# A change to a kernel

A Trainium2 kernel in raw Bass. Each change is traced through the code before it is run; then its result is given, and at the end why.

## The inputs

From the reference program:

~~~python
kernel_name = 'mk_decoder_preln_d1_seqx_r4_7cb0f6'
~~~

The reference program's inputs, by name, type and shape:

~~~text
x: float32 [2, 1024, 256]
ctx_768: float32 [2, 77, 192]
L0_attn_Wq: float32 [256, 256]
L0_attn_bq: float32 [256]
L0_attn_Wk: float32 [256, 256]
L0_attn_bk: float32 [256]
L0_attn_Wv: float32 [256, 256]
L0_attn_bv: float32 [256]
L0_attn_Wo: float32 [256, 256]
L0_attn_bo: float32 [256]
L0_attn_Wrf: float32 [1, 16, 16, 64]
L0_xattn_Wq: float32 [256, 256]
L0_xattn_bq: float32 [256]
L0_xattn_Wk: float32 [192, 256]
L0_xattn_bk: float32 [256]
L0_xattn_Wv: float32 [192, 256]
L0_xattn_bv: float32 [256]
L0_xattn_Wo: float32 [256, 256]
L0_xattn_bo: float32 [256]
L0_ffn_w_q: float32 [256, 512]
L0_ffn_w_k: float32 [256, 512]
L0_ffn_w_gate: float32 [256, 64]
L0_ffn_value_experts: float32 [8, 8, 256, 64]
L0_ffn_output_experts: float32 [8, 8, 64, 256]
~~~

## The kernel

This version passes the check below. Parts that the changes do not touch are left out, as marked.

~~~python
import concourse.bass as bass
from concourse import mybir
from contextlib import ExitStack
def decoder_layer(nc: bass.Bass, d, out: bass.AP):
    fp32 = mybir.dt.float32
    fp32r = mybir.dt.float32r
    bf16 = mybir.dt.bfloat16
    u32 = mybir.dt.uint32
    ALU = mybir.AluOpType
    ACT = mybir.ActivationFunctionType
    AX = mybir.AxisListType
    ACROSS_MAX = bass.bass_isa.ReduceOp.max
    P = 128
    B, S, D = d["x"].shape
    TT = S // P
    CH = 512
    NC = S // CH
    TC = CH // P
    DA = D // P
    HALF = P // 2
    H1, HD1, NF = 16, 16, 64
    V1W = HD1 + 1
    PAIRS1 = H1 // 2
    WIN = 3 * 2 * V1W
    FIRST_SUMS = H1 // 2 + 2
    EPS_LN = 1e-5
    H2, HD2 = 8, 32
    DCP, SKV = d["ctxT"].shape[0], d["ctxT"].shape[2] // B
# ... lines 29 to 37 left out
    PAIRS3 = H3 // 2
    SCALE3 = float(HD3) ** -0.5
    HK = H3 * HD3
    G = H3 * E3
    BLOCKS = [(c, j) for c in range(NC) for j in range(TC * (c + 1))]
    NB = len(BLOCKS)
    NEP = E3 * PAIRS3
    RING = 3
    SLOTS = 2
    MASKS = 4
    FOLD = S // P
    SUMMED = [(0, 0), (0, 1), (0, 2), (1, 0), (1, 1), (1, 2), (0, 3), (1, 3)]
    SUMMED += [(e, p) for e in range(2, E3) for p in range(PAIRS3)]
    STEP_OF = {at: n for n, at in enumerate(SUMMED)}
    GW = G + H3
    ctx = ExitStack()
    with ctx:
        def sb(name, shape, dt=fp32):
            return ctx.enter_context(nc.sbuf_tensor(name, shape, dt))
        X = sb("X", [P, B, TT, D])
# ... lines 58 to 89 left out
        REGION = 15636
        region = sb("region", [P, REGION])
        at = [0]
        def view(words):
            v = region[:, at[0]:at[0] + words]
            at[0] += words
            assert at[0] <= REGION, at
            return v
# ... lines 98 to 130 left out
        PT = view(RING * 2 * CH).rearrange("p (n h s) -> p n h s", n=RING, h=2)
        after = at[0]
# ... lines 133 to 150 left out
        k_hi, k_lo, q_hi, q_lo = ([sb(f"{n}{i}", [P, S], fp32r) for i in range(2)]
                                  for n in ("k_hi", "k_lo", "q_hi", "q_lo"))
        o_lo = lambda p: (wide_hi, wide_lo)[p // 2][:, p % 2, :]
        gb = sb("gb", [P, S])
        hot_T = gb[0:G, :].bitcast(bf16)[:, 0:S]
        gate_T = gb[G:GW, :]
        hot_rows = nc.dram_tensor("hot_rows", (B, G, S), bf16, kind="Internal").ap()
        gate_rows = nc.dram_tensor("gate_rows", (B, H3, S), fp32, kind="Internal").ap()
        den_rows = nc.dram_tensor("den_rows", (B, H3, S), fp32, kind="Internal").ap()
        scale_rows = nc.dram_tensor("scale_rows", (B, H3, S), fp32, kind="Internal").ap()
        halves_kept = nc.dram_tensor("halves_kept", (2 * E3, 2, P, 4 * D), fp32, kind="Internal").ap()
        ps = ctx.enter_context(nc.psum_tensor("ps", [P, 8, CH], fp32))
        ROUNDS = [[(1, 0), (5, 1)], [(4, 0)], [(5, 0)], [(6, 0)], [(4, 1), (6, 1)], [(7, 0)], [(7, 1)],
                  [(0, 0), (2, 0)], [(3, 0)]]
        NR = len(ROUNDS)
        PER = dict(
            var_ready=3 * TT, rstd_ready=3 * TT, shift_ready=3 * TT, ve_ready=3 * TT, xn_ready=3 * TT, xnT_ps=3 * TT, xT_ready=3 * TT, bias_added=2 * TT,
            k_ps=2 * NC, k_sb=2 * NC, q_ps=2 * NC, q_sb=2 * NC, v_ps=TT, v_sb=TT, kk_sb=1, kk_ps=1,
            fk_ps=TT, mk_ready=DA * TT, fk_sub=TT, e_ready=TT, ak_top_ready=1, k_max_ready=1, ak_ready=1, w_ready=1, wv_ready=2, v_ones=2,
            n_ps=2, n_sb=1, nT_ps=1, n_blk=6, za_ps=1, n_ready=3,
            f_ps=2 * TT, top_ready=2 * TT * DA, f_sub=2 * TT, f_exp=2 * TT, fT_ps=2 * TT, fT_sb=2 * TT,
            num_ps=2 * TT, cx_ready=2 * TT, cxT_ps=2 * TT, cxT_sb=2 * TT, y_ps=2 * TT,
            q2_ps=2 * NC, q2_sb=2 * NC,
            gate_ps=NC, gate_exp=NC, g_ready=NC, gT_ps=1, gT_a=1,
            val_ps=TT * E3, val_a=TT, val_v=TT * (E3 - 1), v3_ready=TT + 1,
            qk_ps=PAIRS3 * 2 * NC, qk_hi=PAIRS3 * 2 * NC, qk_lo=PAIRS3 * 2 * NC,
            s_ps=PAIRS3 * NR, s_max=PAIRS3 * NR, tile_max=PAIRS3, mxT_ps=PAIRS3, m_row=PAIRS3 * NC,
            st_ps=PAIRS3 * NB, pt_ready=PAIRS3 * NB, av_used=PAIRS3 * NB, added=PAIRS3 * (NB - NC), added_b=NB - NC,
            den_ps=PAIRS3 * NC, den_sb=PAIRS3 * NC, o_sb=PAIRS3 * NC, dc_ready=PAIRS3,
            oT_ready=PAIRS3 * NC, o_round=PAIRS3 * NC, o_lo_ready=PAIRS3 * NC,
            mo_hi_ready=NEP, mo_lo_ready=NEP,
            x_lo=TT, windows_clear=1, piece_hi=2 * E3, piece_lo=2 * E3, mo_used=NEP, bank_full=TC - 1, out_ready=TC,
        )
        sem = {n: ctx.enter_context(nc.semaphore(n)) for n in PER}
        (const_in, cols_in, rows_in, kv_in, side_in, halves_in, wk_in, shift_made, x_next, front_in, later_in, w3_in, expert_in,
         v2_placed, stored, cleared, blocks_clear, casts, w3_hi, w3_lo, c2k_ps, c2v_ps, c2k_sb, c2v_sb, dve_step) = (
            ctx.enter_context(nc.semaphore(n)) for n in (
                "const_in", "cols_in", "rows_in", "kv_in", "side_in", "halves_in", "wk_in", "shift_made", "x_next", "front_in", "later_in",
                "w3_in", "expert_in", "v2_placed", "stored", "cleared", "blocks_clear", "casts", "w3_hi", "w3_lo",
                "c2k_ps", "c2v_ps", "c2k_sb", "c2v_sb", "dve_step"))
        rows_kept, gates_in, den_kept, den_in, scale_kept, gc_in = (
            ctx.enter_context(nc.semaphore(n)) for n in (
                "rows_kept", "gates_in", "den_kept", "den_in", "scale_kept", "gc_in"))
        x_in = [ctx.enter_context(nc.semaphore(f"x_in{i}")) for i in range(TT // 2)]
        mask_in = [ctx.enter_context(nc.semaphore(f"mask_in{i}")) for i in range(MASKS)]
        piece_kept, piece_in, last_in = ([ctx.enter_context(nc.semaphore(f"{n}{i}")) for i in range(SLOTS)]
                                         for n in ("piece_kept", "piece_in", "last_in"))
        block = ctx.enter_context(nc.Block())
        def until(eng, name, b, k):
            if b * PER[name] + k > 0:
                eng.wait_ge(sem[name], b * PER[name] + k)
        SETUP = 1
        LOADS_KV, LOADS_SIDE, LOADS_HALVES, LOADS_FRONT, LOADS_LATER = 3, 1, 8, 3, 4
        N1_RUNS = [(0, 1, 0), (1, PAIRS1 - 1, 2 * V1W), (PAIRS1 - 1, PAIRS1, 4 * V1W)]
        PIECES = 2 * E3
        V2_RUNS = [(h, max(h * SKV, c * P), min((h + 1) * SKV, (c + 1) * P), c)
                   for c in range(K2C) for h in range(FIRST2[c], FIRST2[c] + HEADS2[c])]
        FIRST_OF = [sum(TC * (k + 1) for k in range(c)) for c in range(NC)]
        ENDS = [sum(TC * (k + 1) for k in range(c + 1)) for c in range(NC)]
        RINGED = [u for u in range(NB) if u not in FIRST_OF]
        ORDER = [*range(E3), *range(E3 + SLOTS, PIECES), *range(E3, E3 + SLOTS)]
        PIECES_AT = {(0, 2): 8, (0, 6): 9, (0, 10): 10, (1, 2): 11, (1, 6): 12, (1, 10): 13, (2, 2): 14, (2, 6): 15}
        PARTS = [(p, c) for p in range(PAIRS3) for c in range(NC)]
        ROUND_AT = {(2, 8): 0, (2, 10): 1, (3, 2): 2, (3, 4): 3}
        SCALED_AFTER, NORMALISED_AFTER = 2, 5
        MASKS_AHEAD = SCALED_AFTER + 1
        MASKED_AT = {5: 0, 6: 1}
        STATS_AT = {3 * t + 6: t for t in range(TT)}
        APPLY_AT = {3 * t + 8: t for t in range(TT)}
        TURN_AT = {3 * t + 9: t for t in range(TT)}
        SQUARES_AT = {1: range(0, 2), 2: range(2, 6), 5: range(6, 10), 6: range(10, 14), 7: range(14, 16)}
        QUERIES_AT = {3: (0,), 4: (1,), 7: (2, 3)}
        OFFSET = (0, 10)
        VALUES_AT = OFFSET[1] + TT + 1
        LAST = VALUES_AT + TT
        GATES_AT, GATE_BANK = (VALUES_AT + 2, VALUES_AT + 5), (6, 5)
        PROJECT = [(1, 0), (0, 0), (1, 1), (0, 1)]
        PROJECT_AT = {16: 0, 18: 1, 20: 2, 22: 3}
        ROUNDS_AT = {26: (0, 1), 32: (2, 3), 38: (4, 5), 44: (6, 7), 50: (8,)}
        MAX_ROW_AT = 53
        SUMS_AT = {4: 1, 8: 0}
        ROUND_AHEAD = {3: 1, 5: 3, 7: 5, 9: 7}
        ROUND_BEHIND = {2: 0, 4: 2, 6: 4, 8: 6, 10: 8}
        COMBINED_AT = 6
        NORMALISED_AT = {(2, 0): 0, (3, 0): 1, (3, 9): 2}
        BY_SCALAR = 5
        max_at = lambda t, c: t if t < TC else t + TC * c
        width_of = lambda t, c: min(CH, (t + 1) * P - c * CH)
        def row_bank(b, a, t):
            return 7 if a else 3 if b else 4 + t % 2
        def round_bank(p, m):
            return 4 if p == 0 and m % 2 else 6
        def sums_bank(p, c):
            return 0 if (p, c) == (PAIRS3 - 1, NC - 1) else 4 + c
        def due(s, lag):
            return [(a, s - OFFSET[a] - lag) for a in range(2) if 0 <= s - OFFSET[a] - lag < TT]
        def piece_used(eng, b, q, p=PAIRS3 - 1):
            if q < E3:
                until(eng, "val_ps", b, (q + 1) * TT)
            else:
                until(eng, "mo_used", b, STEP_OF[q - E3, p] + 1)
        def piece_here(eng, b, q, last):
            if b == 0 and q < E3 + SLOTS:
                until(eng, "piece_lo", 0, ORDER.index(q) + 1)
            else:
                fetched = 32 * ((b * PIECES + q - E3 - SLOTS) // SLOTS + 1)
                eng.wait_ge((last_in if last else piece_in)[q % SLOTS], fetched)
        @block.sync
        def _(sp):
            xv = d["x"].rearrange("b (t p) e -> b p t e", p=P)
            ov = out.rearrange("b (t p) e -> b p t e", p=P)
            for i in range(TT // 2):
                sp.dma_start(X[:, 0, 2 * i:2 * i + 2, :], xv[0, :, 2 * i:2 * i + 2, :]).then_inc(x_in[i], 16)
                if i == 0:
                    sp.dma_start(const[:, :], d["const"]).then_inc(const_in, 16)
            for w, n in ((W2k, "W2k"), (W2v, "W2v"), (ctxT, "ctxT")):
                sp.dma_start(w, d[n]).then_inc(kv_in, 16)
            sp.dma_start(WkT[:, :, :], d["WkT"]).then_inc(wk_in, 16)
            sp.dma_start(cols[:, :], d["cols"]).then_inc(cols_in, 16)
            sp.dma_start(bv2, d["bv2"]).then_inc(side_in, 16)
            for i in range(2):
                part = slice(i * HALF, (i + 1) * HALF)
                for k in range(2):
                    to = slice(k * HALF, (k + 1) * HALF)
                    sp.dma_start(side_f[to, 0, i, :], d["const"][part, 0:P]).then_inc(halves_in, 16)
                    sp.dma_start(side_f[to, 1:3, i, :], d["neg_f"][part]).then_inc(halves_in, 16)
            sp.dma_start(rows[:, :, :], d["rows"]).then_inc(rows_in, 16)
            for w, n in ((W0, "W0"), (WvT, "WvT"), (WqT, "WqT")):
                sp.dma_start(w[:, :, :], d[n]).then_inc(front_in, 16)
            for w, n in ((WoT, "WoT"), (W2q, "W2q"), (W2o, "W2o"), (Wg, "Wg")):
                sp.dma_start(w[:, :, :], d[n]).then_inc(later_in, 16)
            sp.dma_start(expert[:, :], d["W3q"]).then_inc(w3_in, 16)
            sp.dma_start(X[:, 1, :, :], xv[1]).then_inc(x_next, 16)
            sp.wait_ge(blocks_clear, 2)
            sp.wait_ge(c2v_sb, B)
            for h, r0, r1, c in V2_RUNS:
                w0 = (h - FIRST2[c]) * V2W
                sp.dma_start(vblk[r0 - c * P:r1 - c * P, :, c, w0:w0 + V2W],
                             v2[r0 - h * SKV:r1 - h * SKV, :, h, :]).then_inc(v2_placed, 16)
            sp.wait_ge(w3_lo, 1)
            sp.dma_start(expert[:, :], d["W3k"]).then_inc(w3_in, 16)
            sp.wait_ge(w3_lo, 2)
            def keep_rows(b):
                until(sp, "gT_a", b, 1)
                sp.dma_start(hot_rows[b], hot_T).then_inc(rows_kept, 16)
                sp.dma_start(gate_rows[b], gate_T).then_inc(rows_kept, 16)
            def fetch_piece(b, q, last):
                cs = slice((PAIRS3 - 1) * D, PAIRS3 * D) if last else slice(0, (PAIRS3 - 1) * D)
                for half, w in enumerate((expert_hi, expert_lo)):
                    sp.dma_start(w[:, q % SLOTS, cs].bitcast(fp32), halves_kept[q, half, :, cs]
                                 ).then_inc((last_in if last else piece_in)[q % SLOTS], 16)
            def fetch_whole(b, q):
                for last in (False, True):
                    fetch_piece(b, q, last)
            def fetch_mask(b, n):
                e, p = SUMMED[n]
                for i in range(2):
                    row = (2 * p + i) * E3 + e
                    sp.dma_start(masks[i * HALF:(i + 1) * HALF, n % MASKS, :],
                                 hot_rows[b, row:row + 1, :].broadcast_to([HALF, S])
                                 ).then_inc(mask_in[n % MASKS], 16)
            def load_piece(k):
                q = ORDER[k]
                sp.dma_start(expert[:, :], d["value_experts" if q < E3 else "output_experts"][:, q % E3, :]
                             ).then_inc(expert_in, 16)
            def keep_piece(k):
                until(sp, "piece_lo", 0, k + 1)
                if k + 1 < PIECES:
                    load_piece(k + 1)
                for half, w in enumerate((expert_hi, expert_lo)):
                    sp.dma_start(halves_kept[ORDER[k], half], w[:, k % SLOTS, :].bitcast(fp32)
                                 ).then_inc(piece_kept[k % SLOTS], 16)
            def spread_sums(b, p):
                until(sp, "den_sb", b, NC * (p + 1))
                for i in range(2):
                    sp.dma_start(den_rows[b, 2 * p + i:2 * p + i + 1, :], den[i * HALF:i * HALF + 1, :]
                                 ).then_inc(den_kept, 16)
                if p == 0:
                    sp.wait_ge(rows_kept, 32 * (b + 1))
                    sp.dma_start(gc, gate_rows[b].rearrange("h (p e) -> p h e", e=FOLD)).then_inc(gc_in, 16)
                sp.wait_ge(den_kept, 32 * (b * PAIRS3 + p + 1))
                sp.dma_start(dc, den_rows[b, 2 * p:2 * p + 2, :].rearrange("h (p e) -> p h e", e=FOLD)
                             ).then_inc(den_in, 16)
            def spread_scales(b, p):
                until(sp, "dc_ready", b, p + 1)
                sp.dma_start(scale_rows[b, 2 * p:2 * p + 2, :].rearrange("h (p e) -> p h e", e=FOLD), dc
                             ).then_inc(scale_kept, 16)
                until(sp, "oT_ready", b, NC * p)
                sp.wait_ge(scale_kept, 16 * (b * PAIRS3 + p + 1))
                for i in range(2):
                    sp.dma_start(gb[i * HALF:(i + 1) * HALF, :],
                                 scale_rows[b, 2 * p + i:2 * p + i + 1, :].broadcast_to([HALF, S])
                                 ).then_inc(gates_in, 16)
# ... lines 344 to 372 left out
                def next_mask(n):
                    until(sp, "mo_lo_ready", b, n + 1)
                    fetch_mask(b, n + MASKS)
# ... lines 376 to 399 left out
        def _(pool):
            cleared_so_far = [0]
            def clear(what, value):
                pool.memset(what, value).then_inc(cleared, 1)
                cleared_so_far[0] += 1
                pool.wait_ge(cleared, cleared_so_far[0])
            clear(minus_half[:, :], -0.5)
            def piece_low(b, q):
                g = b * PIECES + q
                until(pool, "piece_hi", b, q + 1)
                pool.tensor_tensor(expert_lo[:, g % SLOTS, :], expert[:, :],
                                   expert_hi[:, g % SLOTS, :].bitcast(fp32), ALU.subtract
                                   ).then_inc(sem["piece_lo"], 1)
                until(pool, "piece_lo", b, q + 1)
            for b in range(B):
# ... lines 415 to 428 left out
                def add_bias(b, a, t):
                    until(pool, "xn_ready", b, a * TT + t + 1)
                    if b + a + t == 0:
                        pool.wait_ge(rows_in, 16)
                    pool.tensor_tensor(X[:, b, t, :], X[:, b, t, :], rows[:, 1 + a, :],
                                       ALU.add).then_inc(sem["bias_added"], 1)
                    until(pool, "bias_added", b, a * TT + t + 1)
                def norm_step(b, a, s):
                    if s < TT:
                        rstd_of(b, a, s)
                    if s and a < 2:
                        add_bias(b, a, s - 1)
# ... lines 441 to 457 left out
                if b == 0:
                    for t in range(0, TT, 2):
                        rstd_of_two(t)
                    for t in range(TT):
                        add_bias(b, 0, t)
                until(pool, "oT_ready", b, 0)
                pool.memset(N1w, 0.0).then_inc(sem["windows_clear"], 1)
                until(pool, "windows_clear", b, 1)
# ... lines 466 to 491 left out
                def outputs_low(k):
                    p, c = PARTS[k]
                    cs = slice(c * CH, (c + 1) * CH)
                    until(pool, "o_round", b, k + 1)
                    pool.tensor_tensor(o_lo(p)[:, cs], oT[:, p, cs], o_lo(p)[:, cs].bitcast(fp32),
                                       ALU.subtract).then_inc(sem["o_lo_ready"], 1)
                    until(pool, "o_lo_ready", b, k + 1)
                def add_up(p, u):
                    c, j = BLOCKS[u]
                    lo, k = max(0, j - TC * c) * P, p * len(RINGED) + RINGED.index(u)
                    heads = slice(0, 2 if p < PAIRS3 - 1 else 1)
                    until(pool, "pt_ready", b, p * NB + u + 1)
                    if j == 1:
                        until(pool, "av_used", b, p * NB + FIRST_OF[c] + 1)
                    pool.tensor_tensor(acc(c)[:, heads, lo:CH], acc(c)[:, heads, lo:CH],
                                       PT[:, k % RING, heads, lo:CH], ALU.add).then_inc(sem["added"], 1)
                    until(pool, "added", b, k + 1)
                for p in range(PAIRS3):
                    for u in range(NB):
                        if u in RINGED:
                            add_up(p, u)
                        if b == 0 and (p, u) in PIECES_AT:
                            piece_low(b, PIECES_AT[p, u])
                        if (p, u) in ROUND_AT:
                            outputs_low(ROUND_AT[p, u])
                for k in range(len(ROUND_AT), len(PARTS)):
                    outputs_low(k)
                for n in range(NEP):
# ... lines 520 to 524 left out
        def _(act):
            def copy(dst, src, name):
                act.activation(dst, src, ACT.Copy).then_inc(sem[name], 1)
            def norm_apply(b, a, t):
                i, idx = t % 4, a * TT + t
                until(act, "shift_ready", b, idx + 1)
                if idx >= 2:
                    until(act, "xnT_ps", b, idx - 1)
                act.activation(xn[:, t % 2, :], X[:, b, t, :], ACT.Identity, bias=shift[:, i, 0:1],
                               scale=rstd[:, i, 0:1]).then_inc(sem["xn_ready"], 1)
            def norm_evac(b, a, t):
                until(act, "xnT_ps", b, a * TT + t + 1)
                if a == 2:
                    act.activation(wide_hi[:, :, t * P:(t + 1) * P],
                                   ps[:, 7, 0:D].rearrange("p (a s) -> p a s", a=DA), ACT.Copy)
                copy(xT[:, :, t * P:(t + 1) * P],
                     ps[:, row_bank(b, a, t), 0:D].rearrange("p (a s) -> p a s", a=DA), "xT_ready")
            def biased(dst, n, bank, col, ready, name, b):
                c, half = n // 2, n % 2
                until(act, ready, b, n + 1)
                act.activation(dst[:, half, c * CH:(c + 1) * CH], ps[:, bank + n % 2, :], ACT.Identity,
                               bias=cols[:, col + half:col + half + 1]).then_inc(sem[name], 1)
            def piece_high(b, q):
                g = b * PIECES + q
                act.wait_ge(expert_in, 16 * (g + 1))
                if SLOTS <= q < E3 + SLOTS:
                    piece_used(act, b, q - SLOTS)
                if q >= SLOTS:
                    act.wait_ge(piece_kept[q % SLOTS], 32 * (q // SLOTS))
                copy(expert_hi[:, g % SLOTS, :], expert[:, :], "piece_hi")
# ... lines 555 to 574 left out
            for b in range(B):
# ... lines 576 to 595 left out
                def gates(c):
                    until(act, "gate_ps", b, c + 1)
                    act.activation(g3[:, c * TC:(c + 1) * TC].rearrange("p t h e -> p (t h e)"),
                                   ps[:, GATE_BANK[c], 0:TC * G], ACT.Exp, scale=-1.0).then_inc(sem["gate_exp"], 1)
                def features_exp(a, t):
                    wide, scale = (H1 * NF, 1.0) if a == 0 else (K2, SCALE2)
                    until(act, "f_sub", b, a * TT + t + 1)
                    act.activation(phi[:, t % 2, 0:wide], phi[:, t % 2, 0:wide], ACT.Exp,
                                   scale=scale).then_inc(sem["f_exp"], 1)
# ... lines 605 to 644 left out
                def projected_high(p, n):
                    (which, c), i = PROJECT[n], p % 2
                    until(act, "qk_ps", b, p * 2 * NC + n + 1)
                    if p >= 2:
                        until(act, "st_ps", b, (p - 1) * NB)
                    dst = (q_hi, k_hi)[which][i]
                    act.activation(dst[:, c * CH:(c + 1) * CH], ps[:, 6 + n % 2, :], ACT.Copy,
                                   scale=(SCALE3, 1.0)[which]).then_inc(sem["qk_hi"], 1)
                def rounded(k):
                    p, c = PARTS[k]
                    until(act, "oT_ready", b, k + 1)
                    if k == 0:
                        until(act, "qk_ps", b, PAIRS3 * 2 * NC)
                    copy(o_lo(p)[:, c * CH:(c + 1) * CH], oT[:, p, c * CH:(c + 1) * CH], "o_round")
                def weights(p, u):
                    c, j = BLOCKS[u]
                    lo, g = max(0, j - TC * c) * P, p * NB + u
                    until(act, "st_ps", b, g + 1)
                    if j == 0:
                        dst = acc(c)
                        if p:
                            until(act, "den_ps", b, NC * (p - 1) + c + 1)
                    else:
                        k = p * len(RINGED) + RINGED.index(u)
                        dst = PT[:, k % RING]
                        if k >= RING:
                            p0, r0 = divmod(k - RING, len(RINGED))
                            until(act, "av_used", b, p0 * NB + RINGED[r0] + 1)
                            until(act, "added", b, k - RING + 1)
                            if p0 == PAIRS3 - 1:
                                until(act, "added_b", b, r0 + 1)
                    act.activation(dst[:, :, lo:CH], ps[:, 2 * (g % 2):2 * (g % 2) + 2, 0:CH - lo], ACT.Exp
                                   ).then_inc(sem["pt_ready"], 1)
                def outputs(p, c):
                    until(act, "av_used", b, p * NB + ENDS[c])
                    copy(oT[:, p, c * CH:(c + 1) * CH], ps[:, 4 + c, :], "o_sb")
                def sums(p, c):
                    until(act, "den_ps", b, NC * p + c + 1)
                    if c == 0 and p:
                        act.wait_ge(den_kept, 32 * (b * PAIRS3 + p))
                    copy(den[:, c * CH:(c + 1) * CH], ps[:, sums_bank(p, c), :], "den_sb")
                if b == 0:
                    for q in range(SLOTS, SLOTS + 2):
                        piece_high(b, q)
                for n in range(2 * NC):
                    projected_high(0, n)
                if b == 0:
                    for q in range(SLOTS + 2, E3):
                        piece_high(b, q)
                for p in range(PAIRS3):
                    for u in range(NB):
                        weights(p, u)
                        if u == 0:
                            for n in range(2 * NC if p + 1 < PAIRS3 else 0):
                                if p and n == NC:
                                    outputs(p - 1, 1)
                                projected_high(p + 1, n)
                            if p == PAIRS3 - 1:
                                outputs(p - 1, 1)
                        if u == ENDS[0]:
                            outputs(p, 0)
                        if u in SUMS_AT and (p or SUMS_AT[u] == 0):
                            sums(p - SUMS_AT[u], SUMS_AT[u])
                        if b == 0 and (p, u) in PIECES_AT:
                            piece_high(b, PIECES_AT[p, u])
                        if (p, u) in ROUND_AT:
                            rounded(ROUND_AT[p, u])
                for k in range(len(ROUND_AT), NC * (PAIRS3 - 1)):
                    rounded(k)
                outputs(PAIRS3 - 1, 1)
                sums(PAIRS3 - 1, 1)
                for k in range(NC * (PAIRS3 - 1), len(PARTS)):
                    rounded(k)
                for n in range(NEP):
                    if b + 1 < B and n in APPLY_AT:
                        norm_apply(b + 1, 0, APPLY_AT[n])
                    if b + 1 < B and n in TURN_AT:
                        norm_evac(b + 1, 0, TURN_AT[n])
        @block.vector
        def _(dve):
            steps = [0]
            def step(ins):
                steps[0] += 1
                ins.then_inc(dve_step, 1)
                dve.wait_ge(dve_step, steps[0])
            def norm_stats(b, a, t):
                i, idx = t % 4, a * TT + t
                step(dve.bn_stats(st[:, t % 2, :], X[:, b, t, :]))
                if idx >= 4:
                    until(dve, "shift_ready", b, idx - 3)
                dve.bn_aggr(mv[:, i, :], st[:, t % 2, :]).then_inc(sem["var_ready"], 1)
            dve.memset(kblk[:, :, :, :], 0.0).then_inc(blocks_clear, 1)
            dve.memset(vblk[:, :, :, :], 0.0).then_inc(blocks_clear, 1)
            for t in range(TT):
                if t % 2 == 0:
                    dve.wait_ge(x_in[t // 2], 16)
                norm_stats(0, 0, t)
            for t in range(BY_SCALAR, TT):
                until(dve, "shift_ready", 0, t + 1)
                until(dve, "xn_ready", 0, t)
                until(dve, "xnT_ps", 0, t - 1)
                dve.tensor_scalar(xn[:, t % 2, :], X[:, 0, t, :], mv[:, t % 4, 0:1], rstd[:, t % 4, 0:1],
                                  ALU.subtract, ALU.mult).then_inc(sem["xn_ready"], 1)
            dve.wait_ge(const_in, 16)
            dve.wait_ge(side_in, 16 * LOADS_SIDE)
            step(dve.memset(v2[:, :, :, HD2:V2W], 1.0))
            for bb in range(B):
                dve.wait_ge(c2v_ps, B)
                dve.tensor_tensor(v2[:, bb, :, 0:HD2],
                                  ps[0:SKV, 6, bb * D:(bb + 1) * D].rearrange("p (h k) -> p h k", h=H2),
                                  bv2[0:SKV].rearrange("p (h k) -> p h k", h=H2),
                                  ALU.add).then_inc(c2v_sb, 1)
            dve.wait_ge(halves_in, 16 * LOADS_HALVES)
            dve.tensor_copy(side[:, 0:6, :], side_f.rearrange("p w i s -> p (w i) s")).then_inc(casts, 1)
            dve.memset(ones_b, 1.0).then_inc(casts, 1)
            dve.memset(ones_f, 1.0).then_inc(casts, 1)
            dve.scalar_tensor_tensor(minus_tile[:, :], ident[:, 0:TT], -1.0, ident[:, HALF:HALF + TT],
                                     ALU.mult, ALU.subtract).then_inc(casts, 1)
            for b in range(B):
                dve.memset(V1[:, :, :, HD1:V1W], 1.0).then_inc(sem["v_ones"], 1)
                dve.memset(V1_all[:, TT * H1 * V1W:], 1.0).then_inc(sem["v_ones"], 1)
                def key_weights():
                    until(dve, "kk_ps", b, 1)
                    step(dve.scalar_tensor_tensor(ak_all, ps[:, 6, 0:TT * H1], -0.5, mk_all, ALU.mult, ALU.add))
                    dve.tensor_reduce(ak_top, ak.rearrange("p t h -> p h t"), AX.X, ALU.max
                                      ).then_inc(sem["ak_top_ready"], 1)
                for t in range(TT):
                    f = ps[:, 2 - 2 * (t % 2):4 - 2 * (t % 2), :].rearrange("p g (a h f) -> p a g h f", a=DA, f=NF)
                    m4 = mk[:, t, :].rearrange("p (a g h) -> p a g h", a=DA, g=2)
                    e4 = E1[:, t, :].rearrange("p (a g h f) -> p a g h f", a=DA, g=2, f=NF)
                    until(dve, "fk_ps", b, t + 1)
                    for a in range(DA):
                        dve.tensor_reduce(m4[:, a], f[:, a], AX.X, ALU.max).then_inc(sem["mk_ready"], 1)
# ... lines 778 to 820 left out
                def place_sums():
                    until(dve, "nT_ps", b, 1)
                    until(dve, "windows_clear", b, 1)
                    nT = ps[:, 5, :].rearrange("p (k w) -> p k w", w=HALF)
                    for k0, k1, w0 in N1_RUNS:
                        dve.tensor_copy(N1w[0:HALF, k0:k1, w0:w0 + V1W], nT[0:HALF, k0:k1, 0:V1W]
                                        ).then_inc(sem["n_blk"], 1)
                        dve.tensor_copy(N1w[HALF:P, k0:k1, w0 + V1W:w0 + 2 * V1W], nT[HALF:P, k0:k1, V1W:2 * V1W]
                                        ).then_inc(sem["n_blk"], 1)
                for s in range(LAST):
                    if s - 2 in GATES_AT:
                        gates(GATES_AT.index(s - 2))
                    for a, t in due(s, 0):
                        i = t % 2
                        H = (H1, H2)[a]
                        until(dve, "f_ps", b, a * TT + t + 1)
                        F = (NF, SKV)[a]
# ... lines 838 to 858 left out
                    for a, t in due(s, 2):
                        i = t % 2
                        H, HD, W = (H1, HD1, V1W) if a == 0 else (H2, HD2, V2W)
# ... lines 862 to 880 left out
                def projected_low(p, n):
                    (which, c), i = PROJECT[n], p % 2
                    cs, bank = slice(c * CH, (c + 1) * CH), ps[:, 6 + n % 2, :]
                    until(dve, "qk_hi", b, p * 2 * NC + n + 1)
                    if which:
                        last = dve.tensor_tensor(k_lo[i][:, cs], bank, k_hi[i][:, cs].bitcast(fp32), ALU.subtract)
                    else:
                        last = dve.scalar_tensor_tensor(q_lo[i][:, cs], bank, SCALE3, q_hi[i][:, cs].bitcast(fp32),
                                                        ALU.mult, ALU.subtract)
                    last.then_inc(sem["qk_lo"], 1)
                def maximum(p, m):
                    if m == 0:
                        until(dve, "mxT_ps", b, p)
                    if m + p == 0:
                        until(dve, "v3_ready", b, 1)
                    until(dve, "s_ps", b, p * NR + m + 1)
                    from_col, first = 0, round_bank(p, m)
                    for t, c in ROUNDS[m]:
                        w, at = width_of(t, c), max_at(t, c)
                        last = dve.tensor_reduce(mx[:, :, at:at + 1], ps[:, first:first + 2, from_col:from_col + w], AX.X, ALU.max)
                        from_col += w
                    last.then_inc(sem["s_max"], 1)
                    if m == COMBINED_AT:
                        until(dve, "s_max", b, p * NR + m + 1)
                        dve.tensor_tensor(mx[:, :, TC:TT], mx[:, :, TC:TT], mx[:, :, TT:TT + TC], ALU.max
                                          ).then_inc(sem["tile_max"], 1)
                def max_row(p):
                    until(dve, "mxT_ps", b, p + 1)
                    if b + p == 0:
                        dve.wait_ge(casts, 4)
                    if p >= 2:
                        until(dve, "st_ps", b, (p - 1) * NB)
                    for c in range(NC):
                        ts = slice(c * TC, (c + 1) * TC)
                        dve.tensor_tensor(m_rows[:, p % 2, :].rearrange("p (t s) -> p t s", t=TT)[:, ts],
                                          ps[:, 6, 0:P].unsqueeze(1).broadcast_to([P, TC, P]),
                                          minus_tile[:, ts].unsqueeze(2).broadcast_to([P, TC, P]), ALU.mult
                                          ).then_inc(sem["m_row"], 1)
                def scaled(p):
                    dve.wait_ge(den_in, 16 * (b * PAIRS3 + p + 1))
                    step(dve.reciprocal(dc, dc))
                    dve.wait_ge(gc_in, 16 * (b + 1))
                    dve.tensor_tensor(dc, dc, gc[:, 2 * p:2 * p + 2, :], ALU.mult).then_inc(sem["dc_ready"], 1)
                def normalise(p):
                    dve.wait_ge(gates_in, 32 * (b * PAIRS3 + p + 1))
                    for c in range(NC):
                        cs = slice(c * CH, (c + 1) * CH)
                        until(dve, "o_sb", b, NC * p + c + 1)
                        dve.tensor_tensor(oT[:, p, cs], oT[:, p, cs], gb[:, cs], ALU.mult
                                          ).then_inc(sem["oT_ready"], 1)
                def add_up(u):
                    c, j = BLOCKS[u]
                    p, r = PAIRS3 - 1, RINGED.index(u)
                    lo, k = max(0, j - TC * c) * P, p * len(RINGED) + r
                    until(dve, "pt_ready", b, p * NB + u + 1)
                    if j == 1:
                        until(dve, "av_used", b, p * NB + FIRST_OF[c] + 1)
                    if r:
                        until(dve, "added_b", b, r)
                    dve.tensor_tensor(acc(c)[:, 1, lo:CH], acc(c)[:, 1, lo:CH], PT[:, k % RING, 1, lo:CH], ALU.add
                                      ).then_inc(sem["added_b"], 1)
                def masked_high(n):
                    p, i = SUMMED[n][1], n % 2
                    dve.wait_ge(mask_in[n % MASKS], 32 * ((b * NEP + n) // MASKS + 1))
                    if n < 2:
                        until(dve, "st_ps", b, (PAIRS3 - 1 + n) * NB)
                    else:
                        until(dve, "mo_used", b, n - 1)
                    dve.tensor_tensor(k_hi[i][:, :], oT[:, p, :], masks[:, n % MASKS, :], ALU.mult
                                      ).then_inc(sem["mo_hi_ready"], 1)
                def masked_low(n):
                    p, i = SUMMED[n][1], n % 2
                    until(dve, "o_lo_ready", b, NC * (p + 1))
                    dve.tensor_tensor(q_hi[i][:, :], o_lo(p).bitcast(fp32), masks[:, n % MASKS, :], ALU.mult
                                      ).then_inc(sem["mo_lo_ready"], 1)
                for n in range(TT, TT * E3):
                    e, t = n // TT, n % TT
                    until(dve, "val_ps", b, n + 1)
                    if e == 1:
                        until(dve, "val_a", b, t + 1)
                    chosen = hot[:, t, :, e].bitcast(u32)
                    dve.copy_predicated(V3[:, t].rearrange("p (h k) -> p h k", k=HD3),
                                        chosen.unsqueeze(2).broadcast_to([P, H3, HD3]),
                                        ps[:, n % 4, :].rearrange("p (h k) -> p h k", k=HD3)
                                        ).then_inc(sem["val_v"], 1)
                    if n - 1 in PROJECT_AT:
                        projected_low(0, PROJECT_AT[n - 1])
                    for m in ROUNDS_AT.get(n, ()):
                        maximum(0, m)
                    if n == MAX_ROW_AT:
                        max_row(0)
                for p in range(PAIRS3):
                    for u in range(NB):
                        if p + 1 < PAIRS3:
                            if u == 0:
                                if p:
                                    max_row(p)
                                for n in range(2 * NC):
                                    projected_low(p + 1, n)
                            for at in (ROUND_AHEAD, ROUND_BEHIND):
                                if u in at:
                                    maximum(p + 1, at[u])
                        else:
                            if u == 0:
                                max_row(p)
                            if u in RINGED:
                                add_up(u)
                        if p and u == (4 if p == PAIRS3 - 1 else 5):
                            scaled(p - 1)
                        if p == PAIRS3 - 1 and u in MASKED_AT:
                            (masked_high, masked_low)[MASKED_AT[u]](0)
                        if (p, u) in NORMALISED_AT:
                            normalise(NORMALISED_AT[p, u])
                for n in range(NEP):
                    if n:
                        masked_high(n)
                        masked_low(n)
                    if n == SCALED_AFTER:
                        scaled(PAIRS3 - 1)
                    if n == NORMALISED_AFTER:
                        normalise(PAIRS3 - 1)
                        until(dve, "oT_ready", b, len(PARTS))
                    if b + 1 < B and n in STATS_AT:
                        if n == min(STATS_AT):
                            dve.wait_ge(x_next, 16)
                        norm_stats(b + 1, 0, STATS_AT[n])
                for i in range(TC):
                    if i < TC - 1:
                        until(dve, "bank_full", b, i + 1)
                    else:
                        until(dve, "mo_used", b, NEP)
                    dve.tensor_tensor(X[:, b, 2 * i:2 * i + 2, :],
# ... lines 1013 to 1015 left out
        def _(pe):
            mm = pe.matmul
            def norm_transpose(b, a, t):
                idx = a * TT + t
                until(pe, "xn_ready", b, idx + 1)
                until(pe, "xT_ready", b, idx if b + a else idx - 1)
                for h in range(DA):
                    last = pe.transpose(ps[:, row_bank(b, a, t), h * P:(h + 1) * P],
                                        xn[:, t % 2, h * P:(h + 1) * P], ident)
                last.then_inc(sem["xnT_ps"], 1)
# ... lines 1026 to 1044 left out
            def projection(n, bank, w, name):
                c, half = n // 2, n % 2
                for i in range(DA):
                    last = mm(ps[:, bank + n % 2, :], w[:, i, half * P:(half + 1) * P],
                              xT[:, i, c * CH:(c + 1) * CH], start=(i == 0), stop=(i == DA - 1))
                last.then_inc(sem[name], 1)
            def cross_keys(a):
                for i in range(2):
                    last = mm(ps[:, 7, a * B * SKV:(a + 1) * B * SKV], W2k[:, i, a * P:(a + 1) * P], ctxT[:, i, :],
                              start=(i == 0), stop=(i == 1))
                last.then_inc(c2k_ps, 1)
            def cross_values(bb):
                for i in range(2):
                    last = mm(ps[0:SKV, 6, bb * D:(bb + 1) * D], ctxT[:, i, bb * SKV:(bb + 1) * SKV], W2v[:, i, :],
                              start=(i == 0), stop=(i == 1))
                last.then_inc(c2v_ps, 1)
            pe.wait_ge(const_in, 16)
            def key_projection(b, n):
                until(pe, "xT_ready", b, (n // 2 + 1) * TC)
                if n >= 2:
                    until(pe, "k_sb", b, n - 1)
                projection(n, 0, WkT, "k_ps")
            def key_features(b, t):
                until(pe, "k_sb", b, 2 * NC if t else 2)
                if t >= 2:
                    until(pe, "fk_sub", b, t - 1)
                for a in range(DA):
                    for g in range(2):
                        r, wide = slice(g * HALF, (g + 1) * HALF), CH // 2
                        last = mm(ps[:, 2 - 2 * (t % 2) + g, a * wide:(a + 1) * wide],
                                  kqT[r, a, t * P:(t + 1) * P], W0[r, a, g * wide:(g + 1) * wide],
                                  start=True, stop=True)
                last.then_inc(sem["fk_ps"], 1)
# ... lines 1078 to 1093 left out
            for b in range(B):
# ... lines 1095 to 1125 left out
                def gates(c):
                    until(pe, "xT_ready", b, 2 * TT + (c + 1) * TC)
                    until(pe, "cx_ready", b, 2 * TT)
                    if c:
                        until(pe, "var_ready", b, 3 * TT)
                    for t in range(TC):
                        for i in range(DA):
                            last = mm(ps[:, GATE_BANK[c], t * G:t * G + 96],
                                      xT[:, i, (c * TC + t) * P:(c * TC + t + 1) * P], Wg[:, i, :],
                                      start=(t + i == 0), stop=(t == TC - 1 and i == DA - 1), skip_group_check=True)
                    last.then_inc(sem["gate_ps"], 1)
# ... lines 1137 to 1230 left out
                def project(p, n):
                    which, c = PROJECT[n]
                    if n >= 2:
                        until(pe, "qk_lo", b, p * 2 * NC + n - 1)
                    elif p:
                        until(pe, "m_row", b, NC * p)
                    parts = [(w, x, i) for i in range(DA)
                             for w, x in ((W3_hi, wide_hi), (W3_lo, wide_hi), (W3_hi, wide_lo))]
                    for k, (w, x, i) in enumerate(parts):
                        last = mm(ps[:, 6 + n % 2, :], w[:, which, i, p * P:(p + 1) * P], x[:, i, c * CH:(c + 1) * CH],
                                  start=(k == 0), stop=(k == len(parts) - 1))
                    last.then_inc(sem["qk_ps"], 1)
                def half_of(h):
                    return slice(h * HALF, (h + 1) * HALF)
# ... lines 1245 to 1272 left out
                def max_rows(p):
                    until(pe, "tile_max", b, p + 1)
                    until(pe, "s_max", b, (p + 1) * NR)
                    pe.transpose(ps[:, 6, 0:P], mx_all, ident).then_inc(sem["mxT_ps"], 1)
# ... lines 1277 to 1321 left out
                def sums(p, c):
                    until(pe, "added", b, p * len(RINGED) + ENDS[c] - c - 1)
                    if sums_bank(p, c) == 0:
                        until(pe, "pt_ready", b, PAIRS3 * NB)
                    if p == PAIRS3 - 1:
                        until(pe, "added_b", b, ENDS[c] - c - 1)
                    if sums_bank(p, c) == 4 + c:
                        until(pe, "o_sb", b, NC * p + c + 1)
                    for h in range(2):
                        last = mm(ps[half_of(h), sums_bank(p, c), :], ones_f, acc(c)[:, h, :], start=True, stop=True)
                    last.then_inc(sem["den_ps"], 1)
# ... lines 1333 to 1350 left out
                for p in range(PAIRS3):
# ... lines 1352 to 1360 left out
                    for u in range(1, NB - 1, 2):
# ... lines 1362 to 1364 left out
                        transposed(p, u + 1)
                        early = SUMS_AT.get(u + 1) == 1
                        if early and p:
                            sums(p - 1, 1)
                        if more and u + 1 in ROUND_BEHIND:
                            scores(p + 1, ROUND_BEHIND[u + 1])
                        if u + 1 in SUMS_AT and not early:
                            sums(p, 0)
                        weigh(p, u - 1)
# ... lines 1374 to 1384 left out
                    def high(t):
                        for w in (expert_hi, expert_lo):
                            mm(ps[:, 4 + t // 2, t % 2 * D:(t % 2 + 1) * D], k_hi[n % 2][:, t * P:(t + 1) * P],
                               w[:, slot, columns], start=(n == 0 and t % 2 == 0 and w is expert_hi),
                               stop=False, skip_group_check=True)
                    def low(t):
                        return mm(ps[:, 4 + t // 2, t % 2 * D:(t % 2 + 1) * D], q_hi[n % 2][:, t * P:(t + 1) * P],
                                  expert_hi[:, slot, columns], start=False, stop=(n == NEP - 1),
                                  skip_group_check=True)
# ... lines 1394 to 1413 left out
                    last.then_inc(sem["mo_used"], 1)
                    if b + 1 < B and n in TURN_AT:
                        norm_transpose(b + 1, 0, TURN_AT[n])
def kernel(x, ctx_768, L0_attn_Wq, L0_attn_bq, L0_attn_Wk, L0_attn_bk, L0_attn_Wv, L0_attn_bv, L0_attn_Wo,
# ... lines 1418 to 1423 left out
    P = 128
    arr = lambda a: np.asarray(a)
    def halves(w):
        w = arr(w)
        return w.reshape(w.shape[0] // P, P, -1).transpose(1, 0, 2)
    x, c = arr(x), arr(ctx_768)
    B, S, D = x.shape
    DC = c.shape[2]
# ... lines 1432 to 1438 left out
    E, H, _, K = ve.shape
# ... lines 1440 to 1444 left out
    TT = S // P
    const = np.concatenate([
        np.eye(P), np.where(r // NF == k // NF, 1e-6, 0.0),
        (r // HD1 == np.arange(96)[None, :]), (r % (H * E) == np.arange(H * E)[None, :]),
        np.tile(np.arange(E)[None, :], (P, 1))], axis=1).astype(f)
# ... lines 1450 to 1470 left out
    for name, a in data.items():
        a = np.ascontiguousarray(a)
        arrays[f"in_{name}"] = a
        d[name] = nc.dram_tensor(f"in_{name}", a.shape, mybir.dt.from_np(a.dtype), kind="ExternalInput").ap()
    out = nc.dram_tensor("out_0", (B, S, D), mybir.dt.from_np(x.dtype), kind="ExternalOutput").ap()
# ... lines 1476 to 1479 left out
~~~

## The check

Each version is built for the chip and then run in the instruction-level simulator with its race detector on. The run must end, and the outputs must be finite and agree with the reference within bounds. A version can fail by a data race, a semaphore race, a deadlock, NaN or inf, wrong values, a read of memory that it has not written, or a refusal by the build. The simulator fills memory that was never written with NaN and refuses most reads of bytes that still belong to an earlier tile. The race detector takes semaphore waits and drains, with what follows from them, as order. Queue order serves between TensorE's matmuls and transposes, except in the row-tile case below; on another engine it does not order a compute instruction's write after an earlier compute instruction's read, whatever the distance. It also counts as data races, when nothing orders them, two engines on one PSUM bank and 32-partition quadrant, reads included; two matmuls from different row tiles of one tiling mode into one bank and quadrant; and two Pool instructions in which different Q7 cores both read or both write the same 16 partitions, the cores being counted from each operand's start partition. A wait on an engine's compute instruction covers its earlier compute instructions. Most reads of SBUF or PSUM bytes last written under another tensor's name are refused, padding included.

## Change 1, to the kernel above

~~~diff
--- before.py
+++ after.py
@@ -211,10 +211,10 @@
         ORDER = [*range(E3), *range(E3 + SLOTS, PIECES), *range(E3, E3 + SLOTS)]
         PIECES_AT = {(0, 2): 8, (0, 6): 9, (0, 10): 10, (1, 2): 11, (1, 6): 12, (1, 10): 13, (2, 2): 14, (2, 6): 15}
         PARTS = [(p, c) for p in range(PAIRS3) for c in range(NC)]
-        ROUND_AT = {(2, 8): 0, (2, 10): 1, (3, 2): 2, (3, 4): 3}
+        ROUND_AT = {(2, 4): 0, (2, 5): 1, (3, 2): 2, (3, 4): 3}
         SCALED_AFTER, NORMALISED_AFTER = 2, 5
         MASKS_AHEAD = SCALED_AFTER + 1
-        MASKED_AT = {5: 0, 6: 1}
+        MASKED_AT = {2: 0, 3: 1}
         STATS_AT = {3 * t + 6: t for t in range(TT)}
         APPLY_AT = {3 * t + 8: t for t in range(TT)}
         TURN_AT = {3 * t + 9: t for t in range(TT)}
@@ -228,11 +228,11 @@
         PROJECT_AT = {16: 0, 18: 1, 20: 2, 22: 3}
         ROUNDS_AT = {26: (0, 1), 32: (2, 3), 38: (4, 5), 44: (6, 7), 50: (8,)}
         MAX_ROW_AT = 53
-        SUMS_AT = {4: 1, 8: 0}
+        SUMS_AT = {2: 1, 6: 0}
         ROUND_AHEAD = {3: 1, 5: 3, 7: 5, 9: 7}
         ROUND_BEHIND = {2: 0, 4: 2, 6: 4, 8: 6, 10: 8}
         COMBINED_AT = 6
-        NORMALISED_AT = {(2, 0): 0, (3, 0): 1, (3, 9): 2}
+        NORMALISED_AT = {(2, 0): 0, (3, 0): 1, (3, 11): 2}
         BY_SCALAR = 5
         max_at = lambda t, c: t if t < TC else t + TC * c
         width_of = lambda t, c: min(CH, (t + 1) * P - c * CH)
@@ -709,9 +709,9 @@
                             piece_high(b, PIECES_AT[p, u])
                         if (p, u) in ROUND_AT:
                             rounded(ROUND_AT[p, u])
+                outputs(PAIRS3 - 1, 1)
                 for k in range(len(ROUND_AT), NC * (PAIRS3 - 1)):
                     rounded(k)
-                outputs(PAIRS3 - 1, 1)
                 sums(PAIRS3 - 1, 1)
                 for k in range(NC * (PAIRS3 - 1), len(PARTS)):
                     rounded(k)
~~~

### Trace

1. The diff, hunk by hunk.
   - `ROUND_AT`: rounds 0 and 1 move from (2,8),(2,10) to (2,4),(2,5) on Act (`rounded`) and Pool (`outputs_low`). It touches o_lo, `o_round`, `o_lo_ready`.
   - `MASKED_AT`: masked_high(0) and masked_low(0) move from u=5,6 to u=2,3 of the last pair. It touches k_hi[0], q_hi[0], masks slot 0.
   - `SUMS_AT`: sums(p-1,1) moves to u=2 and sums(p,0) to u=6. It touches banks 5 and 4, `den_ps`, `den_sb`.
   - `NORMALISED_AT`: normalise(2) moves from (3,9) to (3,11). It touches oT[:,2], gb.
   - Act: `outputs(PAIRS3 - 1, 1)` now precedes rounded(4) and rounded(5).

2. Counts: two chunks give NB=12, FIRST_OF=[0,4], ENDS=[4,12] and ten ringed blocks. PIECES ends at 16, so E3=8. `NC * (PAIRS3 - 1)` and the o_lo layout fit PAIRS3=4.

3. Does rounded(0) at (2,4) write wide_hi too early? It waits `qk_ps` 16, which Act already met in projected_high(3,3) at (2,0). It also waits `oT_ready` 1, from normalise(0) on Vector at (2,0). That needs scaled(0) at (1,5) and den_sb 2, now given at (1,2). Pool waits `o_round` 1 and 2. No cycle shows in the printed lines.

4. Sums: PE handles u+1=2, then 6. sums(p-1,1) writes bank 5 after `o_sb` 2(p-1)+2, which Act gives at (p,0). sums(p,0) waits added 10p+3 and o_sb 2p+1. outputs(p,0) runs on Act at u=4, before Act's sums at u=6. For p=1 the acc(1) rewrite at u=4 waits den_ps 2, issued at u+1=2. Bank 5 is read by Act at (p,2), before weights(p,4) in Act order. The waits inside `weigh` are left out.

5. Act sums(1,0) at (1,6) waits den_kept 32, from spread_sums(0), which needs den_sb 2 from (1,2). Piece 12 comes after it on Act at the same u. SP's interleaving of pieces and sums is left out, so no cycle can be claimed.

6. masked_high(0) at (3,2): does it overwrite k_hi[0] while read? `st_ps` 36 covers pair 2. oT[:,0] is covered since normalise(1) at (3,0) waited on gates_in, whose spread_scales(1) waited `oT_ready` 2. masked_low(0) needs o_lo_ready 2, given by Pool at (2,5). Where SP first fetches mask 0 is left out.

7. normalise(2) at (3,11): scaled(2) at (3,4) feeds spread_scales(2), so gates_in 96 (b=0) arrives. gb is not rewritten until `oT_ready` 6. No deadlock shows in the printed lines; add_up(11) precedes it.

8. Who orders its write of oT[:,2] before the next Vector read? SUMMED[2]=(0,2), so masked_high(2) reads oT[:,2,:]. Its waits are mask_in[2] and `until(dve, "mo_used", b, n - 1)`, that is mo_used 1.
   - Before the change, add_up(11) waited added_b 9, given by add_up(10), which followed normalise(2) on Vector. A wait on an engine's compute instruction covers its earlier compute instructions, so the write was ordered.
   - Also, rounded(5) waited oT_ready 6 before outputs(3,1), so an o_sb 8 wait would carry it.
   - Now add_up(11) comes before normalise(2), so neither its own wait nor PE's added_b 10 covers normalise(2). outputs(3,1) comes before rounded(5), so o_sb 8 no longer carries oT_ready 6.

9. Other covers, b=0. masked_high(1) waits st_ps 48 and mo_used 0 (it takes the `n < 2` arm). masked_low(1) waits o_lo_ready 4, from Pool's outputs_low(3) at (3,4). mo_used 1 follows from masks made at (3,2),(3,3), both before normalise(2). spread_scales(3) waits oT_ready 6, but Vector sees its gates_in only at n=5. `until(dve, "oT_ready", b, len(PARTS))` also comes at n=5. Only a left-out PE wait such as den_sb 8 ahead of mm(0) could carry it, and sums(3,1) using bank 0 gives bank 5 no need of that.

10. Does Vector's queue serve? The Trainium skill's VectorE page says the DRAIN does not make a same-engine read after write safe. It also says one intervening op removed the stale read in measurement, and two lie between here. The race detector, however, takes waits and drains as order and, between compute instructions, grants queue order only to TensorE's matmuls and transposes, except in the row-tile case.

11. Rounds 4 and 5 after outputs(3,1): that needs av_used 48, which waits on neither of these two rounds. Pool's outputs_low(4) follows, and masked_low(2) needs o_lo_ready 6. This closes.

12. Forecast: the SP and PE waits left out are possible closers or hazards. The strongest finding is masked_high(2) reading oT[:,2] with no printed wait after normalise(2), since both earlier covers are gone. A data race is expected.

Verdict before the run: it fails with a data race (chance of passing: 36 in 100).

### Result

The version failed with a data race.

~~~text
RaceCondition: Single-core race (core 0)
READ(region) without proper synchronization with prior op WRITE(region) which is DVE instruction #405, but this READ is only synchronized with DVE instructions through #404.
Prior Instruction I-3576 : DVE TensorTensor wait:S[o_sb]>=5 out=[dt.float32@region_set+6144:[[15636, 128], [1, 512]]] in=[dt.float32@region_set+6144:[[15636, 128], [1, 512]], dt.float32@gb_set:[[1024, 128], [1, 512]]] op=AluOpType.mult  update:S[oT_ready]++1
Current Instruction I-3586 : DVE TensorTensor wait:S[mo_used]>=1 out=[dt.float32r@k_hi0_set:[[1024, 128], [1, 1024]]] in=[dt.float32@region_set+6144:[[15636, 128], [1, 1024]], dt.bfloat16@region_set+24576:[[31272, 128], [1, 1024]]] op=AluOpType.mult  update:S[mo_hi_ready]++1
~~~

## Trying a fix

Step 8 found it. #405 is `normalise(2)` chunk 0 (`o_sb` 5 is its wait; its write brings `oT_ready` to 5), #404 likely `add_up(11)`, and the reader `masked_high(2)` waits `mo_used` 1. It needs `oT_ready` 6, best in `masked_high`, wherever `NORMALISED_AT` puts the write.

~~~diff
--- before.py
+++ after.py
@@ -943,4 +943,5 @@
                     p, i = SUMMED[n][1], n % 2
                     dve.wait_ge(mask_in[n % MASKS], 32 * ((b * NEP + n) // MASKS + 1))
+                    until(dve, "oT_ready", b, NC * (p + 1))
                     if n < 2:
                         until(dve, "st_ps", b, (PAIRS3 - 1 + n) * NB)
~~~

`oT_ready` 6 counts both chunk writes of pair 2 before `masked_high(2)`. Counts 2 and 4 are issued before n=0 and n=1, and 8 is already awaited after `normalise(3)` at n=5, so no wait precedes its increments. `masked_low` has `o_lo_ready`, which follows Act's `oT_ready` waits. All moved lines stay. The risk is a later fault in left-out SP or PE lines, hidden so far because the run stopped here. Chance of passing: 86 in 100.

The patched version passed the check.

The run confirms that `oT_ready` 6 orders the read; the patched version was not run on a chip. The patch cures the fault. At the other calls its count already has to be reached, so it gives up no overlap that the code allows, and every moved line stays. Moving `normalise(2)` back to (3,9) would likely also serve, at the cost of that hunk. The hunks were passed only together; none was tested alone.

## Why change 1 failed

The deciding rule is the check's: queue order does not serve on Vector, so only a wait or drain, with what follows from it, orders the read.

In the passing kernel `normalise(2)` ran at (3,9), `add_up(10)` followed it, and `add_up(11)` waited for `added_b` 9, which `add_up(10)` gives. A wait on an engine's compute instruction covers its earlier compute instructions, so that protected these lines.

The Trainium skill's VectorE page denies that the DRAIN makes a read after write safe, but one intervening Vector op removed the stale read in measurement. `masked_high(1)` and `masked_low(1)` lie between here, so likely only the checker objects; a measurement is no guarantee.

The trace in hindsight. The forecast was right, and by the real cause; step 8 decided it.

Step 9 is false in "and mo_used 0": `masked_high(1)` takes the `n < 2` arm and waits for its mask and `st_ps` 48, not for `mo_used`. At b=0 a count of 0 would emit no wait, so the conclusion is untouched.

Step 9's open doubt, a left-out PE wait such as `den_sb` 8, is settled: nothing ordered the first write before the read. Step 8's `o_sb` 8 route rests on left-out PE lines, so step 12's "both earlier covers" is proven for `added_b` alone. Steps 4, 5 and 6 left `weigh` and SP's order open; the patched version's pass settles those for the check. No second fault showed.

To carry over. When a write on Vector, Act or Pool is moved past the last same-engine instruction whose completion is waited for, recount which wait now covers it before that engine's next read of those bytes. Count also waits carried through another engine whose calls were reordered in the same change.
